# A change to a kernel

A Trainium2 kernel in raw Bass. Each change is traced through the code before it is run; then its result is given, and at the end why.

## The inputs

The reference program's inputs, by name, type and shape:

~~~text
x: float32 [3125, 256]
src: int32 [53125]
dst: int32 [53125]
L0_gnn_W1: float32 [256, 256]
L0_gnn_b1: float32 [256]
L0_gnn_W2: float32 [256, 256]
L0_gnn_b2: float32 [256]
L0_ffn_Wr: float32 [256, 8]
L0_ffn_br: float32 [8]
L0_ffn_ln_g: float32 [8, 256]
L0_ffn_ln_b: float32 [8, 256]
L0_ffn_W1: float32 [8, 256, 1024]
L0_ffn_b1: float32 [8, 1024]
L0_ffn_W2: float32 [8, 1024, 256]
L0_ffn_b2: float32 [8, 256]
L1_gnn_W: float32 [8, 256, 32]
L1_gnn_a: float32 [8, 160]
L1_ffn_gate_w: float32 [256, 16]
L1_ffn_gate_b: float32 [16]
L1_ffn_w1: float32 [16, 256, 512]
L1_ffn_b1: float32 [16, 512]
L1_ffn_w2: float32 [16, 512, 256]
L1_ffn_b2: float32 [16, 256]
L1_ffn_gamma: float32 [256]
L1_ffn_beta: float32 [256]
~~~

## The kernel

This version passes the check below. Parts that the changes do not touch are left out, as marked.

~~~python
import concourse.bass as bass
from concourse import mybir
from contextlib import ExitStack
F32 = mybir.dt.float32
BF16 = mybir.dt.bfloat16
FP16 = mybir.dt.float16
I32 = mybir.dt.int32
ALU = mybir.AluOpType
ACT = mybir.ActivationFunctionType
AX = mybir.AxisListType.X
P = 128
N, D, E = 3125, 256, 53125
# ... lines 13 to 18 stand in the diff
Q = (E + NT * (P - 1)) // P
HALF = 10
SLOTS = 2 * HALF
PAIRS = SLOTS // 2
# ... lines 23 to 25 left out
QP = -(-Q // 16) * 16
NOWHERE = QP * P
MID = N // 2
HEADS, HD = 8, 32
# ... lines 30 to 38 left out
ROWG = EC // 4
TOP = 2
FEW = 4
LAYERS = (dict(name="L0", experts=8, hidden=1024), dict(name="L1", experts=16, hidden=512))
for layer in LAYERS:
    layer["blocks"] = (TOP * N + layer["experts"] * (P - 1)) // P
class Names:
    whole = ExitStack()
    def __init__(self, nc, stage):
        self.nc, self.stage, self.ctx, self.sems = nc, stage, ExitStack(), []
# ... lines 49 to 54 left out
                def _(pool):
                    for one in self.sems:
                        pool.sem_clear(one)
        return self.ctx.__exit__(*error)
    def sb(self, name, shape, dt=F32):
        return self.ctx.enter_context(self.nc.sbuf_tensor(f"{self.stage}_{name}", shape, dt))
    def ps(self, name, dt=F32):
        return self.ctx.enter_context(self.nc.psum_tensor(f"{self.stage}_{name}", [P, 512], dt))
    def gather_sem(self, name):
        return Names.whole.enter_context(self.nc.semaphore(f"{self.stage}_{name}"))
    def sem(self, name):
        self.sems.append(self.ctx.enter_context(self.nc.semaphore(f"{self.stage}_{name}")))
        return self.sems[-1]
def rows(dram, t0, t1):
    return dram[t0 * P:t1 * P, :].rearrange("(t p) d -> p t d", p=P)
# ... lines 70 to 74 left out
def tile_of(x, t):
    return x[:, bass.ds(t, 1), :].rearrange("p t d -> p (t d)")
class Norm:
    GROUP = 5
    MINE = 3
    def __init__(self, m, tag):
# ... lines 81 to 96 left out
    def count(self, nc, x, t):
# ... lines 98 to 132 left out
def constants(nc, c):
    with Names(nc, "const") as m:
        count = m.sb("count", [P, QP], I32)
# ... lines 136 to 164 left out
            def _(ve):
                ve.wait_ge(made, 2)
                nc.vector.tensor_copy(c["count_f"][:, :], count[:, 0:P])
                nc.vector.tensor_copy(c["count_h"][:, :], count[:, :])
                nc.vector.tensor_copy(c["count_b"][:, :], count[:, 0:P])
                nc.vector.tensor_copy(c["lane_f"][:, :], lane[:, :])
                ve.wait_ge(made, 9)
                nc.vector.tensor_copy(c["before_b"][:, :], c["before"][:, :])
                nc.vector.tensor_copy(c["ones_b"][:, :], c["ones"][:, :]).then_inc(copied, 1)
                ve.wait_ge(copied, 1)
def sort_edges(nc, c, e, o, src, dst, low_d):
    tile_f, low_f, dst_f, pos_q, pos_r = o["tile_f"], o["low_f"], o["dst_f"], o["pos_q"], o["pos_r"]
    with Names(nc, "sort") as m:
# ... lines 178 to 187 left out
        prior = m.sb("prior", [P, (EC + 1) * BINS])
        pos = m.sb("pos", [P, EC])
# ... lines 190 to 195 left out
        tiles = m.sb("tiles", [P, DEPTH, PIECE * BINS], BF16)
# ... lines 197 to 209 left out
        filled, loaded, low_ready, low_out = m.sem("filled"), m.sem("loaded"), m.sem("low_ready"), m.sem("low_out")
        rows_ready, turned, cols_ready = m.sem("rows_ready"), m.sem("turned"), m.sem("cols_ready")
# ... lines 212 to 220 left out
        end, act_same = m.sem("end"), m.sem("act_same")
        tick = m.sem("tick")
        prior_v = prior[:, :].rearrange("p (c t) -> p c t", t=BINS)
        full = E - 3 * ROWG * P
        with nc.Block() as block:
# ... lines 226 to 320 left out
            def _(pe):
# ... lines 322 to 341 left out
                total = prior_v[:, EC, :]
                nc.tensor.matmul(ps_x[:, 0:BINS], c["ones"][:, :], total, start=True, stop=True)
                nc.tensor.matmul(ps_x[:, BINS:2 * BINS], c["before"][:, :], total, start=True, stop=True)
# ... lines 345 to 433 left out
                nc.vector.tensor_copy(e["tiles"][:, :], tile_i[:, 0:Q:PACK])
# ... lines 435 to 438 left out
                    nc.vector.tensor_tensor(e["tiles"][:, :], e["tiles"][:, :], tile_i[:, j:Q:PACK], ALU.bitwise_or)
                    ve.drain()
                def compare(piece, s):
                    nc.vector.tensor_scalar(lane_hot[:, s, :], low_b[:, s, :], c["lane_f"][:, 0:1], None, ALU.is_equal).then_inc(lane_ready, 1)
# ... lines 443 to 482 left out
def place_edges(nc, c, e, o, slot_d):
    tile_f, low_f, dst_f, pos_q, pos_r = o["tile_f"], o["low_f"], o["dst_f"], o["pos_q"], o["pos_r"]
    with Names(nc, "place") as m:
# ... lines 486 to 492 left out
        empty_ready, place_ready, dst_ready, src_ready, placed, all_placed = (
            m.sem(n) for n in ("empty_ready", "place_ready", "dst_ready", "src_ready", "placed", "all_placed"))
        slots_ready, slots_turned, rows_kept, rows_out, end, tick = (
            m.sem(n) for n in ("slots_ready", "slots_turned", "rows_kept", "rows_out", "end", "tick"))
        groups = [(g, min(P, QP - g * P)) for g in range(-(-QP // P))]
        with nc.Block() as block:
            @block.sync
            def _(sp):
                sp.wait_ge(rows_kept, 1)
                for g, n in groups:
                    sp.dma_start(slot_d[g * P:g * P + n, :], slot_rows[0:n, g, :]).then_inc(rows_out, 16)
                sp.wait_ge(rows_out, 16 * len(groups))
# ... lines 505 to 525 left out
            def _(pool):
                with pool.Fori(0, EC // PLACES) as i:
                    for g in range(PLACES // SOME):
                        mine = slice(g * SOME, (g + 1) * SOME)
                        pool.wait_ge(place_ready, PLACES * i + SOME * (g + 1))
                        pool.wait_ge(placed, PLACES * i + SOME * (g + 1))
                        pool.sem_inc(tick, 1)
                        nc.gpsimd.tensor_tensor(src_hot[:, mine, :], lane_of[:, mine, :],
                                                low_f[:, bass.ds(PLACES * i + SOME * g, SOME)].unsqueeze(2).to_broadcast([P, SOME, P]),
                                                ALU.mult).then_inc(src_ready, 1)
            @block.scalar
            def _(act):
                with act.Fori(0, EC // PLACES) as i:
                    for s in range(PLACES):
                        k = PLACES * i + s
                        act.wait_ge(place_ready, k + 1)
                        act.wait_ge(placed, k + 1)
                        act.sem_inc(tick, 1)
                        nc.scalar.activation(dst_hot[:, s, :], lane_of[:, s, :], ACT.Copy, scale=dst_f[:, bass.ds(k, 1)]).then_inc(dst_ready, 1)
            @block.tensor
            def _(pe):
# ... lines 547 to 549 left out
                pe.sem_inc(placed, PLACES)
                with pe.Fori(0, EC // PLACES) as i:
                    for s in range(PLACES):
# ... lines 553 to 558 left out
                        nc.tensor.matmul(ps_src[:, 0:QP], src_hot[:, s, :], chunk_hot[:, s, :], start=False, stop=False).then_inc(placed, 1)
                nc.tensor.matmul(ps_dst[:, 0:QP], nothing[:, 0:P], nothing[:, :], start=False, stop=True)
                nc.tensor.matmul(ps_src[:, 0:QP], nothing[:, 0:P], nothing[:, :], start=False, stop=True).then_inc(all_placed, 1)
                pe.wait_ge(slots_ready, 1)
                for g, n in groups:
# ... lines 564 to 575 stand in the diff
        self.tick = m.sem("project_tick")
    def over_tiles(self, eng, step, tiles=NT):
        with eng.Fori(0, tiles // 2) as i:
            for s in range(2):
# ... lines 580 to 582 left out
    def tensor(self, nc, pe, ident, weight):
        pe.sem_inc(self.product, 2)
        pe.sem_inc(self.turn_done, 2)
        def turn(t, s):
            pe.wait_ge(self.brought, t + 1)
# ... lines 588 to 592 left out
        def multiply(t, s):
            pe.wait_ge(self.copied, 2 + t + 1)
            pe.wait_ge(self.used, t + 1)
# ... lines 596 to 599 left out
            last.then_inc(self.product, 1)
# ... lines 601 to 606 left out
    def scalar(self, nc, act, keep=None):
        act.sem_inc(self.copied, 2)
        def copy(t, s):
            act.wait_ge(self.turn_done, 2 + t + 1)
            act.wait_ge(self.product, t + 1)
            act.sem_inc(self.tick, 1)
            nc.scalar.activation(self.turned[:, s, :], self.turned_ps[s][:, 0:self.chunks * P], ACT.Copy).then_inc(self.copied, 1)
        def store(t, s):
            act.wait_ge(self.product, 2 + t + 1)
            act.sem_inc(self.tick, 1)
            nc.scalar.activation(keep(t), self.out_ps[s][:, 0:self.width], ACT.Copy).then_inc(self.used, 1)
# ... lines 618 to 620 left out
        act.sem_inc(self.used, 2)
        def step(t, s):
            copy(t + 1, 1 - s)
            store(t, s)
        copy(0, 0)
        self.over_tiles(act, step, NT - 1)
        store(NT - 1, (NT - 1) % 2)
# ... lines 628 to 634 stand in the diff
        def fetch(t, s):
            self.fetch(ve, bring, t, s)
        ve.sem_inc(self.used, 2)
        def finish(t, s):
            ve.wait_ge(self.product, 2 + t + 1)
            ve.sem_inc(self.tick, 1)
            use(t, self.out_ps[s][:, 0:self.width]).then_inc(self.used, 1)
# ... lines 642 to 649 left out
def first_norm(nc, x_in, x, z_d):
    with Names(nc, "norm0") as m:
        z = m.sb("z", [P, NT, D])
        norm = Norm(m, "ln")
        cleared, loaded, normed, stored = m.sem("cleared"), m.sem("loaded"), m.sem("normed"), m.sem("stored")
        with nc.Block() as block:
            @block.sync
            def _(sp):
                sp.wait_ge(cleared, 1)
                load_nodes(sp, x, x_in, loaded)
                sp.wait_ge(normed, 2)
                sp.dma_start(rows(z_d, 0, NT), z[:, :, :]).then_inc(stored, 16)
                sp.wait_ge(stored, 16)
            @block.vector
            def _(ve):
                nc.vector.memset(x[:, NT - 1, :], 0.0).then_inc(cleared, 1)
                ve.wait_ge(loaded, 32)
                norm.vector(nc, ve, x, z, normed)
                ve.wait_ge(stored, 16)
            @block.scalar
            def _(act):
                norm.scalar(nc, act, x, z, normed)
class Gather:
    def __init__(self, m, width, ordered=False):
        self.rows = m.sb("rows", [P, SLOTS, width])
        self.index = m.sb("index", [P, SLOTS], I32)
        self.index_ready = m.sem("index_ready")
        self.width = width
        self.landed = [(m.sem if ordered else m.gather_sem)(f"landed{p}") for p in range(PAIRS)]
        self.freed = m.sem("freed")
        self.tick = m.sem("gather_tick")
    def pool(self, nc, pool, e, table):
        with pool.Fori(0, Q // SLOTS) as i:
            for h in range(2):
                pool.wait_ge(self.freed, 2 * i + h + 1)
                pool.sem_inc(self.tick, 1)
                nc.gpsimd.tensor_copy(self.index[:, h * HALF:(h + 1) * HALF],
                                      e["slot_dst"][:, bass.ds(SLOTS * i + h * HALF, HALF)]).then_inc(self.index_ready, 1)
                pool.wait_ge(self.index_ready, 2 * i + h + 1)
                pool.sem_inc(self.tick, 1)
                for s in range(h * HALF, (h + 1) * HALF):
                    pool.indirect_dma_start(out=self.rows[:, s, :], out_offset=None, in_=table[:, :],
                                            in_offset=bass.IndirectOffsetOnAxis(ap=self.index[:, s:s + 1], axis=0)).then_inc(self.landed[s // 2], 16)
    def load(self, sp, saved_d, i):
        for h in range(2):
            sp.wait_ge(self.freed, 2 * i + h + 1)
            for p in range(h * HALF // 2, (h + 1) * HALF // 2):
                mine = slice(2 * p % HALF * self.width, (2 * p % HALF + 2) * self.width)
                sp.dma_start(self.rows[:, 2 * p:2 * p + 2, :].rearrange("p s w -> p (s w)"),
                             saved_d[bass.ds(2 * i + h, 1), :, mine].rearrange("o p w -> p (o w)")).then_inc(self.landed[p], 16)
def tiles_of(nc, engine, e, part, count):
    per = count // PACK
    packed = nc.values_load_multi_w_load_instructions(e["tiles"][0:1, bass.ds(part * per, per)], engines=[engine],
                                                      min_val=0, max_val=2 ** (BITS * PACK) - 1)[1]
    return [((v >> BITS * j) & 2 ** BITS - 1).with_bounds(min_val=0, max_val=NT - 1) for v in packed for j in range(PACK)]
def aggregate(nc, stage, c, e, table, width, acc, slots, weight=None, saved_d=None):
    blocks = slots.shape[0] // P
    out_width = HROW if weight is not None else D
    banks = HALF // 2
    turns = Q // SLOTS
    with Names(nc, stage) as m:
# ... lines 711 to 717 stand in the diff
            m.sem(n) for n in ("apart", "pick_ready", "scaled_ready", "summed", "added", "weighed", "tick"))
        with nc.Block() as block:
            def scale(pool):
                with pool.Fori(0, turns) as i:
                    for p in range(PAIRS):
                        pool.wait_ge(g.landed[p], 16 * i + 16)
                        pool.sem_inc(tick, 1)
                        nc.gpsimd.tensor_tensor(scaled[:, 2 * p:2 * p + 2, 0:D].rearrange("p s (h d) -> p s h d", d=HD),
                                                g.rows[:, 2 * p:2 * p + 2, 0:D].rearrange("p s (h d) -> p s h d", d=HD),
                                                weight[:, bass.ds((PAIRS * i + p) * 2 * HEADS, 2 * HEADS)].rearrange("p (s h) -> p s h", h=HEADS).unsqueeze(3).to_broadcast([P, 2, HEADS, HD]),
                                                ALU.mult).then_inc(scaled_ready, 1)
            @block.sync
            def _(sp):
                def fill(block):
                    sp.dma_start(slots[bass.ds(block * P, P), :], blank[:, :]).then_inc(zeroed, 16)
# ... lines 733 to 740 left out
                sp.wait_ge(zeroed, 16 * blocks)
            @block.gpsimd
            def _(pool):
                if weight is None:
                    g.pool(nc, pool, e, table)
                else:
                    scale(pool)
# ... lines 748 to 789 left out
                def add(k, s, tile):
                    column = nc.snap(tile * HROW, engines=[nc.vector.engine], min_val=0, max_val=(NT - 1) * HROW)
                    mine = acc[:, bass.ds(column, out_width)]
                    ve.wait_ge(summed, k + 1)
                    ve.wait_ge(added, banks + k)
                    ve.sem_inc(tick, 1)
                    nc.vector.tensor_tensor(mine, mine, ps[s % banks][:, 0:out_width], ALU.add).then_inc(added, 1)
# ... lines 797 to 804 left out
def mean_layer(nc, c, e, a, x, z_d, acc):
    with Names(nc, "mean") as m:
# ... lines 807 to 809 left out
        per = m.sb("per", [P, NT])
        project = Project(m, 2 * KD, D)
        loaded, z_in, end = m.sem("loaded"), m.sem("z_in"), m.sem("end")
        with nc.Block() as block:
            @block.sync
            def _(sp):
                sp.dma_start(z[:, :, :], rows(z_d, 0, NT)).then_inc(z_in, 16)
                for j, name in enumerate(("L0_gnn_W1", "L0_gnn_W2")):
                    sp.dma_start(w[:, j * KD:(j + 1) * KD, :], a[name].rearrange("(k p) o -> p k o", p=P)).then_inc(loaded, 16)
                for j, name in enumerate(("L0_gnn_b1", "L0_gnn_b2")):
                    sp.dma_start(bias[:, j, :], a[name].partition_broadcast(P)).then_inc(loaded, 16)
            @block.vector
            def _(ve):
# ... lines 823 to 825 left out
                ve.wait_ge(loaded, 64)
# ... lines 827 to 833 left out
                def bring(t, place):
                    nc.vector.tensor_copy(place[:, 0:D], tile_of(z, t))
                    return nc.vector.tensor_scalar(place[:, D:2 * D], acc[:, bass.ds(t * HROW, D)], per[:, bass.ds(t, 1)], None, ALU.mult)
                ve.wait_ge(z_in, 16)
                ve.sem_inc(end, 1)
                project.vector(ve, bring, use)
                ve.drain().then_inc(end, 1)
            @block.scalar
            def _(act):
                project.scalar(nc, act)
            @block.tensor
            def _(pe):
                pe.wait_ge(loaded, 64)
                project.tensor(nc, pe, c["ident"][:, :], lambda j: w[:, j, :])
def route(nc, layer, c, a, x, r, w, gate, gate_bias, z_d, xs_d, again):
    EX, NB, H, tag = layer["experts"], layer["blocks"], layer["hidden"], layer["name"]
    low = f"{tag}_ffn_W" if tag == "L0" else f"{tag}_ffn_w"
    with Names(nc, f"route{tag}") as m:
        z = m.sb("z", [P, NT, D])
# ... lines 853 to 859 stand in the diff
        rank = m.sb("rank", [P, EX])
        valid = m.sb("valid", [P, NT])
        best = m.sb("best", [P, TOP, NT])
        first = m.sb("first", [P, NT])
        taken = m.sb("taken", [P, NT, EX])
        hot = m.sb("hot", [P, TOP, NT, EX], BF16)
        before = m.sb("before", [P, TOP, NT, EX], BF16)
        column = m.sb("column", [P, 1 + TOP * NT, EX])
        size_i = m.sb("size_i", [P, EX], I32)
        size_f = m.sb("size_f", [P, EX])
        ends = m.sb("ends", [P, EX])
        base = m.sb("base", [P, EX])
        zeros = m.sb("zeros", [P, TOP * NT])
# ... lines 873 to 880 stand in the diff
        tables, hot_ready, summed, spread, away, pos_ready = m.sem("tables"), m.sem("hot_ready"), m.sem("summed"), m.sem("spread"), m.sem("away"), m.sem("pos_ready")
        place_ready, sent = m.sem("place_ready"), [m.gather_sem(f"sent{s}") for s in range(FEW)]
        kept, tick = m.sem("kept"), m.sem("tick")
        z_done = 1 if z_d is not None else 0
        with nc.Block() as block:
            @block.sync
            def _(sp):
                sp.dma_start(gate_w[:, :, :], gate.rearrange("(k p) e -> p k e", p=P)).then_inc(loaded, 16)
                sp.dma_start(gate_b[:, :], gate_bias.partition_broadcast(P)).then_inc(loaded, 16)
                for ex in range(EX):
                    sp.dma_start(w["first"][:, ex * KD * H:(ex + 1) * KD * H].rearrange("p (k h) -> p k h", h=H),
                                 a[low + "1"][ex].rearrange("(k p) h -> p k h", p=P)).then_inc(w["landed"], 16)
                    sp.dma_start(w["second"][:, ex * H // P * D:(ex + 1) * H // P * D].rearrange("p (k d) -> p k d", d=D),
                                 a[low + "2"][ex].rearrange("(k p) d -> p k d", p=P)).then_inc(w["landed"], 16)
                if z_d is not None:
                    sp.wait_ge(normed, 2)
                    sp.dma_start(rows(z_d, 0, NT), z[:, :, :]).then_inc(kept, 16)
                    sp.wait_ge(kept, 16)
            @block.scalar
            def _(act):
                norm.scalar(nc, act, x, z, normed)
                project.scalar(nc, act)
                if again:
                    act.wait_ge(var_again, 1)
                    nc.scalar.activation(again_root[:, :], again_scale[:, :], ACT.Sqrt).then_inc(rooted_again, 1)
                act.wait_ge(spread, 1)
                nc.scalar.activation(r["weight"][:, 1, :], first[:, :], ACT.Exp).then_inc(away, 1)
            @block.tensor
            def _(pe):
                pe.wait_ge(loaded, 32)
                project.tensor(nc, pe, c["ident"][:, :], lambda j: gate_w[:, j, :])
                pe.wait_ge(hot_ready, 1)
                for k in range(TOP):
                    chosen = hot[:, k, :, :].rearrange("p t e -> p (t e)")
                    nc.tensor.matmul(before_ps[k][:, 0:NT * EX], c["before_b"][:, :], chosen, start=True, stop=True)
                    last = nc.tensor.matmul(total_ps[k][:, 0:NT * EX], c["ones_b"][:, :], chosen, start=True, stop=True)
                last.then_inc(summed, 1)
            @block.vector
            def _(ve):
# ... lines 920 to 933 left out
                nc.vector.tensor_scalar(rank[:, :], c["count_f"][:, 0:EX], -1.0, float(EX), ALU.mult, ALU.add)
# ... lines 935 to 955 left out
                nc.vector.tensor_scalar(first[:, :], r["weight"][:, 1, :], 1.0, None, ALU.add)
# ... lines 957 to 959 left out
                nc.vector.tensor_tensor(r["weight"][:, 1, :], r["weight"][:, 1, :], r["weight"][:, 0, :], ALU.mult)
# ... lines 961 to 982 left out
                    nc.vector.scalar_tensor_tensor(owner_f[:, :], c["count_f"][0:1, 0:NB], ends[0:1, ex:ex + 1], owner_f[:, :], ALU.is_ge, ALU.add)
# ... lines 984 to 986 left out
                nc.vector.tensor_scalar(r["owner"][:, 0:NB], owner_f[:, :], float(EX - 1), None, ALU.min)
                flat = [P, TOP * NT, EX]
# ... lines 989 to 991 left out
                nc.vector.tensor_tensor(prior, prior, base[:, :].unsqueeze(1).to_broadcast(flat), ALU.add)
                ve.drain()
                nc.vector.tensor_tensor(prior, prior, hot[:, :, :, :].rearrange("p k t e -> p (k t) e"), ALU.mult)
# ... lines 995 to 1012 stand in the diff
                with ve.Fori(1, NT // FEW) as i:
                    for s in range(FEW):
                        ve.wait_ge(sent[s], 32 * i)
                        ve.sem_inc(tick, 1)
                        bring(FEW * i + s, s)
                ve.wait_ge(sent[0], 32 * (NT // FEW))
                bring(NT - 1, 0)
                ve.wait_ge(place_ready, NT)
            @block.gpsimd
            def _(pool):
                nc.gpsimd.memset(valid[:, :], 1.0).then_inc(tables, 1)
                pool.wait_ge(tables, 1)
                nc.gpsimd.affine_select(out=valid[:, :], in_=valid[:, :], compare_op=ALU.is_gt, fill=0.0, base=N,
                                        pattern=[[-P, NT]], channel_multiplier=-1).then_inc(tables, 1)
# ... lines 1027 to 1033 stand in the diff
                        pool.sem_inc(tick, 1)
                        send(s, P)
                pool.wait_ge(place_ready, NT)
                pool.sem_inc(tick, 1)
                send(0, TAIL)
                for s in range(FEW):
                    pool.wait_ge(sent[s], 32 * (NT // FEW + (1 if s == 0 else 0)))
def experts(nc, layer, c, a, r, w, xs_d, ys_d):
    EX, NB, H, tag = layer["experts"], layer["blocks"], layer["hidden"], layer["name"]
    HC = H // P
    scaled = tag == "L0"
    func = ACT.Gelu if scaled else ACT.Relu
    w1_all, w2_sb, b1, b2 = w["first"], w["second"], a[f"{tag}_ffn_b1"], a[f"{tag}_ffn_b2"]
    with Names(nc, f"experts{tag}") as m:
        w1_sb = m.sb("w1", [P, 2, KD * H])
# ... lines 1049 to 1055 stand in the diff
        banks = HC // 4
        turn_ps = [m.ps(f"turn_ps{s}") for s in range(2)]
        hid_ps = [[m.ps(f"hid_ps{s}{q}") for q in range(banks)] for s in range(2)]
        out_ps = [m.ps(f"out_ps{s}") for s in range(2)]
        w_in = m.sem("w_in")
# ... lines 1061 to 1068 stand in the diff
            def _(sp):
                sp.dma_start(b1_sb[:, :], b1.rearrange("p e c -> p (e c)")).then_inc(w_in, 16)
                sp.dma_start(b2_sb[:, :], b2.rearrange("e d -> (e d)").partition_broadcast(P)).then_inc(w_in, 16)
                if scaled:
# ... lines 1073 to 1090 stand in the diff
            def _(pe):
                def turn(b, s, count):
                    pe.wait_ge(x_in[s], 16 * count)
                    pe.wait_ge(ready, b + 1)
                    pe.sem_inc(tick, 1)
                    for k in range(KD):
                        last = nc.tensor.transpose(turn_ps[s][:, k * P:(k + 1) * P], xb[:, s, k * P:(k + 1) * P], c["ident"][:, :])
                    last.then_inc(turned, 1)
                def hide(b, s):
                    pe.wait_ge(w1_ready, b + 1)
                    pe.wait_ge(ready, 2 + b + 1)
                    pe.wait_ge(acted, (b + 1) * banks)
                    pe.sem_inc(tick, 1)
                    for hc in range(HC):
# ... lines 1105 to 1108 left out
                        if hc % 4 == 3:
                            last.then_inc(hidden, 1)
                def finish(b, s):
                    ex = pe.value_load(r["owner"][0:1, bass.ds(b, 1)], min_val=0, max_val=EX - 1)
                    pe.wait_ge(acted, (2 + b + 1) * banks)
                    pe.wait_ge(done, b + 1)
# ... lines 1115 to 1118 left out
                    last.then_inc(product, 1)
                pe.sem_inc(product, 2)
# ... lines 1121 to 1134 left out
            def _(act):
                act.sem_inc(acted, 2 * banks)
                act.wait_ge(w_in, loads)
                with act.Fori(0, NB // 2) as i:
                    for s in range(2):
                        b = 2 * i + s
                        ex = act.value_load(r["owner"][0:1, bass.ds(b, 1)], min_val=0, max_val=EX - 1)
                        act.wait_ge(product, b + 1)
                        act.sem_inc(tick, 1)
                        for q in range(banks):
                            act.wait_ge(hidden, b * banks + q + 1)
# ... lines 1146 to 1150 left out
                            last.then_inc(acted, 1)
            @block.vector
            def _(ve):
                def scale(b, s, lagging):
                    ve.wait_ge(turned, 2 + b + 1)
                    if lagging:
# ... lines 1157 to 1162 stand in the diff
                        return
                    for k in range(KD):
                        last = nc.vector.tensor_scalar(xT[:, s, k, :], turn_ps[s][:, k * P:(k + 1) * P], ln[:, 0, bass.ds(ex * KD + k, 1)],
                                                       ln[:, 1, bass.ds(ex * KD + k, 1)], ALU.mult, ALU.add)
                    last.then_inc(ready, 1)
# ... lines 1168 to 1177 stand in the diff
                ve.wait_ge(w["landed"], 16 * 2 * EX)
                scale(0, 0, False)
                scale(1, 1, False)
                scale(2, 0, True)
# ... lines 1182 to 1184 left out
                with ve.Fori(1, NB // 2 - 1) as i:
                    for s in range(2):
                        scale(2 * i + s + 2, s, True)
                        shift(2 * i + s, s, i)
                for s in range(2):
                    shift(NB - 2 + s, s, NB // 2 - 1)
def combine(nc, layer, r, ys_d, target, after):
# ... lines 1192 to 1217 stand in the diff
                if extra:
                    extra.before(ve)
                def add(t, s, n, turn):
                    ve.wait_ge(landed[s], turn)
                    ve.sem_inc(tick, 1)
                    mine = target[0:n, bass.ds(t, 1), :].rearrange("p t d -> p (t d)")
                    for k in range(TOP):
                        nc.vector.scalar_tensor_tensor(mine, ys[0:n, s, k, :], r["weight"][0:n, k, bass.ds(t, 1)], mine, ALU.mult, ALU.add).then_inc(used if k == TOP - 1 else first, 1)
                        if k < TOP - 1:
                            ve.wait_ge(first, t + 1)
                            ve.sem_inc(tick, 1)
                    if extra:
                        ve.wait_ge(used, FEW + t + 1)
                        ve.sem_inc(tick, 1)
# ... lines 1232 to 1239 stand in the diff
                ve.drain().then_inc(end, 1)
            if extra:
                extra.rest(block)
class Finish:
    GROUP = 5
    def __init__(self, nc, m, a, x, z, z_d, out):
        self.nc, self.a, self.x, self.z, self.z_d, self.out = nc, a, x, z, z_d, out
        self.affine = m.sb("affine", [P, 2, D])
        self.norm = Norm(m, "ln")
        self.loaded, self.normed, self.total, self.stored = m.sem("loaded"), m.sem("normed"), m.sem("total"), m.sem("stored")
        self.groups = [slice(g, g + self.GROUP) for g in range(0, NT, self.GROUP)]
    def before(self, ve):
        nc, x = self.nc, self.x
        ve.wait_ge(self.loaded, 48)
        nc.vector.tensor_tensor(x[:, :, :], x[:, :, :], self.affine[:, 1, :].unsqueeze(1).to_broadcast([P, NT, D]), ALU.add)
    def each(self, t):
        self.norm.count(self.nc, self.z, t)
    def vector(self, ve):
        nc, x, z = self.nc, self.x, self.z
        self.norm.moments(nc, ve)
        for n, tiles in enumerate(self.groups):
            ve.wait_ge(self.normed, n + 1)
            nc.vector.tensor_tensor(z[:, tiles, :], z[:, tiles, :], self.affine[:, 0, :].unsqueeze(1).to_broadcast([P, self.GROUP, D]), ALU.mult)
# ... lines 1263 to 1269 stand in the diff
            for tiles in self.groups:
# ... lines 1271 to 1287 stand in the diff
    with Names(nc, "heads") as m:
        z = m.sb("z", [P, NT, D])
        norm = Norm(m, "ln")
        w = m.sb("w", [P, KD, WIDTH])
        scaled = m.sb("scaled", [P, 2, KD, D])
# ... lines 1293 to 1301 left out
        project = Project(m, KD, WIDTH)
        line_ready, turned = m.sem("line_ready"), m.sem("turned")
        loaded, normed, tick, w_ready, rounded, left, row_ready, stored = (
            m.sem(n) for n in ("loaded", "normed", "tick", "w_ready", "rounded", "left", "row_ready", "stored"))
        groups = [slice(g, g + G) for g in range(0, NT, G)]
        def by_head(ap):
            return ap.rearrange("p (h d) -> p h d", d=HD)
        with nc.Block() as block:
            @block.sync
            def _(sp):
                sp.dma_start(w[:, :, 0:D], a["L1_gnn_W"].rearrange("(k p) o -> p k o", p=P)).then_inc(loaded, 16)
                sp.dma_start(att[:, :, :, :].rearrange("p h f d -> p (h f d)"), a["L1_gnn_a"].rearrange("h f -> (h f)").partition_broadcast(P)).then_inc(loaded, 16)
                for n, tiles in enumerate(groups):
                    sp.wait_ge(row_ready, n + 1)
                    sp.dma_start(rows(h_d, tiles.start, tiles.stop), row[:, tiles, 0:HROW]).then_inc(stored, 16)
                sp.wait_ge(stored, 16 * len(groups))
            @block.gpsimd
            def _(pool):
                pool.wait_ge(normed, 2)
                pool.sem_inc(tick, 1)
                project.pool(pool, lambda t, place: nc.gpsimd.tensor_copy(place, tile_of(z, t)))
            @block.scalar
            def _(act):
                norm.scalar(nc, act, x, z, normed)
                project.scalar(nc, act, lambda t: tile_of(row, t))
                for n, tiles in enumerate(groups):
                    act.wait_ge(project.used, 2 + tiles.stop)
                    nc.scalar.activation(split[:, tiles, 0, 0:D], row[:, tiles, 0:D], ACT.Copy).then_inc(rounded, 1)
                    for part in range(2):
                        act.wait_ge(left, 2 * n + part + 1)
                        nc.scalar.activation(split[:, tiles, 1 + part, 0:D], rest[:, part, :, :], ACT.Copy).then_inc(rounded, 1)
            @block.tensor
            def _(pe):
                pe.wait_ge(line_ready, 1)
                flat = line[:, :, :, :, :].rearrange("p j f h d -> p (j f h d)")
                for j in range(2 * KD):
                    last = nc.tensor.transpose(coef_ps[:, j:j + 1], flat[:, j * P:(j + 1) * P], c["ident"][0:1, 0:1])
                last.then_inc(turned, 1)
                pe.wait_ge(w_ready, 1)
                project.tensor(nc, pe, c["ident"][:, :], lambda j: w[:, j, :])
# ... lines 1342 to 1385 left out
def scores(nc, c, e, split, h_d, saved_d, slot_d, coef, score):
# ... lines 1387 to 1389 left out
    W = PARTS * HEADS
    with Names(nc, "scores") as m:
# ... lines 1392 to 1399 left out
        total = m.sb("total", [P, HALF, HEADS])
# ... lines 1401 to 1404 left out
        minus_ready, staged, diffed, absed, sized, joined, multiplied, reduced, kept, summed, tick = (
# ... lines 1406 to 1423 left out
            def _(pool):
                g.pool(nc, pool, e, h_d)
# ... lines 1426 to 1501 left out
                    nc.vector.tensor_scalar(minus[:, f, :], lanes[:, f, :], c["lane_f"][:, 0:1], -1.0, ALU.is_equal, ALU.mult).then_inc(minus_ready, 1)
# ... lines 1503 to 1553 left out
def edge_softmax(nc, c, e, score):
    W = QP * HEADS
    BLK = W // P
    with Names(nc, "softmax") as m:
        slope = m.sb("slope", [P, W])
        node_h = m.sb("node_h", [P, W])
        turned = m.sb("turned", [P, W])
# ... lines 1561 to 1566 left out
        whole = m.sb("whole", [P, QP])
# ... lines 1568 to 1570 left out
        lin, named, moved, scanned, topped, bounded, exped, end = (
            m.sem(n) for n in ("lin", "named", "moved", "scanned", "topped", "bounded", "exped", "end"))
        G = BLK // 4
        emptied = [m.sem(f"emptied{s}") for s in range(2)]
        blocks = [slice(g * 512, (g + 1) * 512) for g in range(G)]
# ... lines 1576 to 1609 left out
            def _(act):
                nc.scalar.activation(node_h[:, :].rearrange("p (q h) -> p q h", h=HEADS), e["slot_node"][:, :].unsqueeze(2).to_broadcast([P, QP, HEADS]), ACT.Copy).then_inc(named, 1)
                act.sem_inc(emptied[1], 1)
                for n in range(1, len(copies), 2):
                    act.wait_ge(moved, n + 1)
                    if n > 3 * G:
                        act.wait_ge(scanned, 1)
                    nc.scalar.activation(copies[n], ps[1][:, 0:copies[n].shape[1]], ACT.Copy).then_inc(emptied[1], 1)
                act.wait_ge(bounded, 1)
                nc.scalar.activation(score[:, :], score[:, :], ACT.Exp).then_inc(exped, 1)
# ... lines 1620 to 1685 left out
def attend(nc, x, acc):
    with Names(nc, "attend") as m:
        per = m.sb("per", [P, NT, HEADS])
        end = m.sem("end")
        acc_v = acc[:, :].rearrange("p (t d) -> p t d", d=HROW)
        with nc.Block() as block:
            @block.vector
            def _(ve):
# ... lines 1694 to 1697 left out
                for hd in range(HEADS):
                    mine = acc_v[:, :, hd * HD:(hd + 1) * HD]
                    nc.vector.tensor_tensor(mine, mine, per[:, :, hd].unsqueeze(2).to_broadcast([P, NT, HD]), ALU.mult)
                ve.drain()
                nc.vector.tensor_tensor(x[:, :, :], x[:, :, :], acc_v[:, :, 0:D], ALU.add).then_inc(end, 1)
                ve.wait_ge(end, 1)
# ... lines 1704 to 1711 stand in the diff
        with Names(nc, f"weights{tag}") as k:
            w = dict(first=k.sb("w1", [P, EX * KD * H]), second=k.sb("w2", [P, EX * H // P * D]), landed=k.sem("landed"))
            route(nc, layer, c, a, x, r, w, gate, bias, z_d, xs_d, first)
            experts(nc, layer, c, a, r, w, xs_d, ys_d)
        if first:
            combine(nc, layer, r, ys_d, x, None)
# ... lines 1718 to 1721 left out
def build(nc, a, out):
    with Names.whole, Names(nc, "all") as keep:
        def dram(name, shape, dt=F32):
            return nc.dram_tensor(name, shape, dt, kind="Internal").ap()
        sb = keep.sb
        c = dict(ident=sb("ident", [P, P]), before=sb("before", [P, P]), ones=sb("ones", [P, P]), before_b=sb("before_b", [P, P], BF16), ones_b=sb("ones_b", [P, P], BF16),
                 count_f=sb("count_f", [P, P]), lane_f=sb("lane_f", [P, 1]), by_head=sb("by_head", [P, 3 * HEADS]))
        e = dict(degree=sb("degree", [P, NT]), tiles=sb("tiles", [1, Q // PACK], I32),
# ... lines 1730 to 1736 stand in the diff
            z_d = dram("z_gnn0", [NR, D])
            first_norm(nc, a["x"], x, z_d)
            with Names(nc, "edges") as k:
                o = dict(low_f=k.sb("low_f", [P, EC]), dst_f=k.sb("dst_f", [P, EC]), pos_q=k.sb("pos_q", [P, EC]),
                         pos_r=k.sb("pos_r", [P, EC]), tile_f=k.sb("tile_f", [P, QP]))
                sort_edges(nc, c, e, o, a["src"], a["dst"], dram("low_lanes", [EC, P], BF16))
# ... lines 1743 to 1782 left out
~~~

## The check

Each version is built for the chip and then run in the instruction-level simulator with its race detector on. The run must end, and the outputs must be finite and agree with the reference within bounds. A version can fail by a data race, a semaphore race, a deadlock, NaN or inf, wrong values, a read of memory that it has not written, or a refusal by the build. The simulator fills memory that was never written with NaN and refuses most reads of bytes that still belong to an earlier tile.

## Change 1, to the kernel above

~~~diff
--- before.py
+++ after.py
@@ -13,6 +13,8 @@
 KD = D // P
 NT = -(-N // P)
 TAIL = N - (NT - 1) * P
+TAGS = 2
+XROW = D + TAGS
 NR = NT * P
 BINS = NT + 1
 EC = -(-E // P)
@@ -564,12 +566,12 @@
                     last = nc.tensor.transpose(ps_x[0:n, g * P:(g + 1) * P], e["slot_src"][:, g * P:g * P + n], c["ident"][:, :])
                 last.then_inc(slots_turned, 1)
 class Project:
-    def __init__(self, m, chunks, width):
+    def __init__(self, m, chunks, width, staged=None):
         self.chunks, self.width = chunks, width
         self.turned_ps = [m.ps(f"turned_ps{s}") for s in range(2)]
         self.out_ps = [m.ps(f"out_ps{s}") for s in range(2)]
         self.turned = m.sb("turned", [P, 2, chunks * P])
-        self.staged = m.sb("staged", [P, 2, chunks * P])
+        self.staged = m.sb("staged", [P, 2, chunks * P]) if staged is None else staged
         self.brought = m.sem("brought")
         self.turn_done, self.copied = m.sem("turn_done"), m.sem("copied")
         self.product, self.used = m.sem("product"), m.sem("used")
@@ -628,7 +630,7 @@
     def fetch(self, eng, bring, t, s):
         eng.wait_ge(self.turn_done, t + 1)
         eng.sem_inc(self.tick, 1)
-        bring(t, self.staged[:, s, :]).then_inc(self.brought, 1)
+        bring(t, self.staged[:, s, 0:self.chunks * P]).then_inc(self.brought, 1)
     def pool(self, pool, bring):
         self.over_tiles(pool, lambda t, s: self.fetch(pool, bring, t, s))
     def vector(self, ve, bring, use):
@@ -711,7 +713,7 @@
         g = Gather(m, width, weight is not None)
         pick = m.sb("pick", [P, 2, HALF, P])
         scaled = m.sb("scaled", [P, SLOTS, HROW]) if weight is not None else None
-        blank = m.sb("blank", [P, D])
+        blank = m.sb("blank", [P, XROW])
         cleared, zeroed = m.sem("cleared"), m.sem("zeroed")
         ps = [m.ps(f"ps{i}") for i in range(banks)]
         apart, pick_ready, scaled_ready, summed, added, weighed, tick = (
@@ -853,7 +855,9 @@
         norm = Norm(m, "ln")
         again_scale = m.sb("again_scale", [P, NT])
         again_root = m.sb("again_root", [P, NT])
-        leaving = m.sb("leaving", [P, 2, D])
+        places = m.sb("places", [P, FEW, XROW])
+        tags = m.sb("tags", [P, NT, TAGS])
+        pos = m.sb("pos", [P, NT, TOP], I32)
         gate_w = m.sb("gate_w", [P, KD, EX])
         gate_b = m.sb("gate_b", [P, EX])
         logits = m.sb("logits", [P, NT, EX])
@@ -873,8 +877,7 @@
         owner_f = m.sb("owner_f", [1, NB])
         pos_f = m.sb("pos_f", [P, TOP, NT])
         index = m.sb("index", [P, FEW, TOP], I32)
-        project = Project(m, KD, EX)
-        places = [leaving[:, s, :] for s in range(2)] + [project.staged[:, s, :] for s in range(2)]
+        project = Project(m, KD, EX, places)
         before_ps = [m.ps(f"before_ps{k}") for k in range(2)]
         total_ps = [m.ps(f"total_ps{k}") for k in range(2)]
         loaded, normed, var_again, rooted_again = (m.sem(n) for n in ("loaded", "normed", "var_again", "rooted_again"))
@@ -995,18 +998,23 @@
                 ve.drain()
                 nc.vector.tensor_reduce(pos_f[:, :, :].rearrange("p k t -> p (k t)"), prior, AX, ALU.add)
                 ve.drain()
-                nc.vector.tensor_copy(r["pos"][:, :, :], pos_f[:, :, :].rearrange("p k t -> p t k")).then_inc(pos_ready, 1)
+                nc.vector.tensor_copy(tags[:, :, 1], pos_f[:, 1, :])
+                nc.vector.tensor_scalar(tags[:, :, 0], c["count_f"][:, 0:NT], float(P), c["lane_f"][:, 0:1], ALU.mult, ALU.add)
+                ve.drain()
+                nc.vector.tensor_scalar(tags[:, :, 0], tags[:, :, 0], float(TOP), float(TOP), ALU.mult, ALU.add)
+                nc.vector.tensor_copy(pos[:, :, :], pos_f[:, :, :].rearrange("p k t -> p t k")).then_inc(pos_ready, 1)
                 if again:
                     ve.wait_ge(rooted_again, 1)
                     nc.vector.reciprocal(again_scale[:, :], again_root[:, :])
                 ve.wait_ge(pos_ready, 1)
                 ve.drain()
                 def bring(t, s):
-                    nc.vector.tensor_copy(index[:, s, :], r["pos"][:, bass.ds(t, 1), :].rearrange("p t k -> p (t k)"))
+                    nc.vector.tensor_copy(index[:, s, :], pos[:, bass.ds(t, 1), :].rearrange("p t k -> p (t k)"))
+                    nc.vector.tensor_copy(places[:, s, D:XROW], tags[:, bass.ds(t, 1), :].rearrange("p t k -> p (t k)"))
                     if again:
-                        op = nc.vector.tensor_scalar(places[s], tile_of(z, t), again_scale[:, bass.ds(t, 1)], None, ALU.mult)
+                        op = nc.vector.tensor_scalar(places[:, s, 0:D], tile_of(z, t), again_scale[:, bass.ds(t, 1)], None, ALU.mult)
                     else:
-                        op = nc.vector.tensor_copy(places[s], tile_of(z, t))
+                        op = nc.vector.tensor_copy(places[:, s, 0:D], tile_of(z, t))
                     op.then_inc(place_ready, 1)
                 for s in range(FEW):
                     bring(s, s)
@@ -1027,7 +1035,7 @@
                 def send(s, n):
                     for k in range(TOP):
                         pool.indirect_dma_start(out=xs_d[:, :], out_offset=bass.IndirectOffsetOnAxis(ap=index[0:n, s, k:k + 1], axis=0),
-                                                in_=places[s][0:n, :], in_offset=None).then_inc(sent[s], 16)
+                                                in_=places[0:n, s, :], in_offset=None).then_inc(sent[s], 16)
                 with pool.Fori(0, NT // FEW) as i:
                     for s in range(FEW):
                         pool.wait_ge(place_ready, FEW * i + s + 1)
@@ -1049,7 +1057,10 @@
         b1_sb = m.sb("b1", [P, EX * HC])
         b2_sb = m.sb("b2", [P, EX * D])
         ln = m.sb("ln", [P, 2, EX * KD]) if scaled else None
-        xb = m.sb("xb", [P, 2, D])
+        xb = m.sb("xb", [P, 2, XROW])
+        slot = m.sb("slot", [P, NB])
+        result = m.sb("result", [P, NB], I32)
+        index = m.sb("index", [P, 2], I32)
         xT = m.sb("xT", [P, 2, KD, P])
         hT = m.sb("hT", [P, 2, HC, P])
         yb = m.sb("yb", [P, 2, D])
@@ -1061,8 +1072,8 @@
         w1_ready = m.sem("w1_ready")
         x_in = [m.sem(f"x_in{s}") for s in range(2)]
         y_out = [m.gather_sem(f"y_out{s}") for s in range(2)]
-        turned, ready, hidden, acted, product, done = (m.sem(n) for n in ("turned", "ready", "hidden", "acted", "product", "done"))
-        tick = m.sem("tick")
+        turned, addressed, ready, hidden, acted, product, done = (m.sem(n) for n in ("turned", "addressed", "ready", "hidden", "acted", "product", "done"))
+        placed, tick = m.sem("placed"), m.sem("tick")
         loads = 16 * (2 + (2 if scaled else 0))
         with nc.Block() as block:
             @block.sync
@@ -1073,18 +1084,22 @@
                     for j, name in enumerate(("L0_ffn_ln_g", "L0_ffn_ln_b")):
                         sp.dma_start(ln[:, j, :], a[name].rearrange("p e k -> p (e k)")).then_inc(w_in, 16)
                 sp.sem_inc(turned, 2)
+                sp.sem_inc(addressed, 2)
                 with sp.Fori(0, NB // 2) as i:
                     for s in range(2):
                         b = 2 * i + s
                         sp.wait_ge(turned, b + 1)
+                        sp.wait_ge(addressed, b + 1)
                         sp.dma_start(xb[:, s, :], xs_d[bass.ds(b * P, P), :]).then_inc(x_in[s], 16)
             @block.gpsimd
             def _(pool):
                 with pool.Fori(0, NB // 2) as i:
                     for s in range(2):
+                        pool.wait_ge(placed, 2 * i + s + 1)
                         pool.wait_ge(done, 2 + 2 * i + s + 1)
                         pool.sem_inc(tick, 1)
-                        pool.dma_start(ys_d[bass.ds((2 * i + s) * P, P), :], yb[:, s, :]).then_inc(y_out[s], 16)
+                        pool.indirect_dma_start(out=ys_d[:, :], out_offset=bass.IndirectOffsetOnAxis(ap=index[:, s:s + 1], axis=0),
+                                                in_=yb[:, s, :], in_offset=None).then_inc(y_out[s], 16)
                 for s in range(2):
                     pool.wait_ge(y_out[s], 16 * (NB // 2))
             @block.tensor
@@ -1157,6 +1172,8 @@
                         ve.wait_ge(hidden, (b - 1) * banks)
                     ve.sem_inc(tick, 1)
                     ex = ve.value_load(r["owner"][0:1, bass.ds(b, 1)], min_val=0, max_val=EX - 1)
+                    nc.vector.scalar_tensor_tensor(result[:, bass.ds(b, 1)], xb[:, s, D + 1:D + 2], slot[:, bass.ds(b, 1)], xb[:, s, D:D + 1],
+                                                   ALU.is_equal, ALU.add).then_inc(addressed, 1)
                     nc.vector.tensor_copy(w1_sb[:, s, :], w1_all[:, bass.ds(ex * (KD * H), KD * H)]).then_inc(w1_ready, 1)
                     if not scaled:
                         nc.vector.tensor_copy(xT[:, s, :, :].rearrange("p k t -> p (k t)"), turn_ps[s][:, 0:D]).then_inc(ready, 1)
@@ -1168,10 +1185,14 @@
                 def shift(b, s, count):
                     ex = ve.value_load(r["owner"][0:1, bass.ds(b, 1)], min_val=0, max_val=EX - 1)
                     ve.wait_ge(product, 2 + b + 1)
+                    ve.wait_ge(addressed, 2 + b + 1)
                     if count is not None:
                         ve.wait_ge(y_out[s], 16 * count)
                     ve.sem_inc(tick, 1)
+                    nc.vector.tensor_copy(index[:, s:s + 1], result[:, bass.ds(b, 1)]).then_inc(placed, 1)
                     nc.vector.tensor_tensor(yb[:, s, :], out_ps[s][:, 0:D], b2_sb[:, bass.ds(ex * D, D)], ALU.add).then_inc(done, 1)
+                nc.vector.tensor_scalar(slot[:, :], c["count_f"][:, 0:NB], float(P), c["lane_f"][:, 0:1], ALU.mult, ALU.add)
+                ve.drain()
                 ve.sem_inc(ready, 2)
                 ve.sem_inc(done, 2)
                 ve.wait_ge(w_in, loads)
@@ -1192,26 +1213,24 @@
     tag = layer["name"]
     with Names(nc, f"combine{tag}") as m:
         ys = m.sb("ys", [P, FEW, TOP, D])
-        index = m.sb("index", [P, FEW, TOP], I32)
-        index_ready, first, used, end, tick = m.sem("index_ready"), m.sem("first"), m.sem("used"), m.sem("end"), m.sem("tick")
-        landed = [m.gather_sem(f"landed{s}") for s in range(FEW)]
+        first, used, end, tick = m.sem("first"), m.sem("used"), m.sem("end"), m.sem("tick")
+        landed = [m.sem(f"landed{s}") for s in range(FEW)]
         extra = after(m) if after else None
         with nc.Block() as block:
-            @block.gpsimd
-            def _(pool):
+            @block.sync
+            def _(sp):
+                if extra:
+                    extra.load(sp)
                 def fetch(t, s, n):
-                    pool.wait_ge(used, t + 1)
-                    pool.sem_inc(tick, 1)
-                    nc.gpsimd.tensor_copy(index[:, s, :], r["pos"][:, bass.ds(t, 1), :].rearrange("p t k -> p (t k)")).then_inc(index_ready, 1)
-                    pool.wait_ge(index_ready, t + 1)
-                    pool.sem_inc(tick, 1)
-                    for k in range(TOP):
-                        pool.indirect_dma_start(out=ys[0:n, s, k, :], out_offset=None, in_=ys_d[:, :],
-                                                in_offset=bass.IndirectOffsetOnAxis(ap=index[0:n, s, k:k + 1], axis=0)).then_inc(landed[s], 16)
-                with pool.Fori(0, NT // FEW) as i:
+                    sp.wait_ge(used, t + 1)
+                    sp.dma_start(ys[0:n, s, :, :].rearrange("p k d -> p (k d)"),
+                                 ys_d[bass.ds(TOP * (P * t + 1), TOP * n), :].rearrange("(p k) d -> p (k d)", k=TOP)).then_inc(landed[s], 16)
+                with sp.Fori(0, NT // FEW) as i:
                     for s in range(FEW):
                         fetch(FEW * i + s, s, P)
                 fetch(NT - 1, 0, TAIL)
+                if extra:
+                    extra.store(sp)
             @block.vector
             def _(ve):
                 ve.sem_inc(used, FEW)
@@ -1232,8 +1251,8 @@
                         extra.each(t)
                 with ve.Fori(0, NT // FEW) as i:
                     for s in range(FEW):
-                        add(FEW * i + s, s, P, 32 * i + 32)
-                add(NT - 1, 0, TAIL, 32 * (NT // FEW) + 32)
+                        add(FEW * i + s, s, P, 16 * i + 16)
+                add(NT - 1, 0, TAIL, 16 * (NT // FEW) + 16)
                 ve.drain()
                 if extra:
                     extra.vector(ve)
@@ -1263,7 +1282,7 @@
             ve.drain()
             nc.vector.tensor_tensor(x[:, tiles, :], x[:, tiles, :], z[:, tiles, :], ALU.add).then_inc(self.total, 1)
     def rest(self, block):
-        nc, a, x, z = self.nc, self.a, self.x, self.z
+        nc, z = self.nc, self.z
         @block.scalar
         def _(act):
             self.norm.root_of_var(nc, act)
@@ -1271,17 +1290,17 @@
                 for t in range(tiles.start, tiles.stop):
                     last = self.norm.write(nc, z, z, t)
                 last.then_inc(self.normed, 1)
-        @block.sync
-        def _(sp):
-            sp.dma_start(z[:, :, :], rows(self.z_d, 0, NT)).then_inc(self.loaded, 16)
-            for j, name in enumerate(("L1_ffn_gamma", "L1_ffn_beta")):
-                sp.dma_start(self.affine[:, j, :], a[name].partition_broadcast(P)).then_inc(self.loaded, 16)
-            for n, tiles in enumerate(self.groups):
-                sp.wait_ge(self.total, n + 1)
-                full = min(tiles.stop, NT - 1)
-                sp.dma_start(rows(self.out, tiles.start, full), x[:, tiles.start:full, :]).then_inc(self.stored, 16)
-            sp.dma_start(self.out[(NT - 1) * P:N, :], x[0:TAIL, NT - 1, :]).then_inc(self.stored, 16)
-            sp.wait_ge(self.stored, 16 * (len(self.groups) + 1))
+    def load(self, sp):
+        sp.dma_start(self.z[:, :, :], rows(self.z_d, 0, NT)).then_inc(self.loaded, 16)
+        for j, name in enumerate(("L1_ffn_gamma", "L1_ffn_beta")):
+            sp.dma_start(self.affine[:, j, :], self.a[name].partition_broadcast(P)).then_inc(self.loaded, 16)
+    def store(self, sp):
+        for n, tiles in enumerate(self.groups):
+            sp.wait_ge(self.total, n + 1)
+            full = min(tiles.stop, NT - 1)
+            sp.dma_start(rows(self.out, tiles.start, full), self.x[:, tiles.start:full, :]).then_inc(self.stored, 16)
+        sp.dma_start(self.out[(NT - 1) * P:N, :], self.x[0:TAIL, NT - 1, :]).then_inc(self.stored, 16)
+        sp.wait_ge(self.stored, 16 * (len(self.groups) + 1))
 def heads(nc, c, a, x, split, h_d, coef):
     G = 5
     WIDTH = HROW + HEADS
@@ -1704,8 +1723,8 @@
 def feed_forward(nc, layer, c, a, x, xs_d, dram, out):
     tag, EX, H, NB = layer["name"], layer["experts"], layer["hidden"], layer["blocks"]
     with Names(nc, f"ffn{tag}") as m:
-        r = dict(weight=m.sb("weight", [P, TOP, NT]), pos=m.sb("pos", [P, NT, TOP], I32), owner=m.sb("owner", [1, NB], I32))
-        ys_d = dram(f"ys_{tag}", [NB * P, D])
+        r = dict(weight=m.sb("weight", [P, TOP, NT]), owner=m.sb("owner", [1, NB], I32))
+        ys_d = dram(f"ys_{tag}", [TOP * (N + 1), D])
         first = tag == "L0"
         z_d = None if first else dram(f"z_{tag}", [NR, D])
         gate, bias = (a["L0_ffn_Wr"], a["L0_ffn_br"]) if first else (a["L1_ffn_gate_w"], a["L1_ffn_gate_b"])
@@ -1730,7 +1749,7 @@
                  slot_dst=sb("slot_dst", [P, QP], I32), slot_src=sb("slot_src", [P, QP]), slot_node=sb("slot_node", [P, QP]))
         x = sb("x", [P, NT, D])
         slot_d = dram("slot_lanes", [QP, P], FP16)
-        slots = {layer["name"]: dram(f"xs_{layer['name']}", [layer["blocks"] * P, D]) for layer in LAYERS}
+        slots = {layer["name"]: dram(f"xs_{layer['name']}", [layer["blocks"] * P, XROW]) for layer in LAYERS}
         with Names(nc, "gnn0") as m:
             c.update(upto=m.sb("upto", [P, P]), count_h=m.sb("count_h", [P, QP], FP16), count_b=m.sb("count_b", [P, P], BF16))
             constants(nc, c)
~~~

### Trace

1. Hunks in order.
 - Constants: `TAGS = 2`, `XROW = D + TAGS` = 258.
 - `Project`: optional `staged` buffer; `fetch` slices `0:self.chunks * P`.
 - `aggregate`: `blank` becomes [P, 258].
 - `route`: `leaving` goes; `places` [P, 4, 258], `tags` [P, 25, 2] and a local `pos` come; `places` is passed as `staged`; `bring` and `send` use it.
 - `experts`: `xb` widens; `slot`, `result`, `index` and semaphores `addressed`, `placed` are new; the store to `ys_d` becomes a scatter.
 - `combine`: Pool gathers become SP loads; `landed` moves to `m.sem` with thresholds of 16.
 - `Finish`: its SP block splits into `load` and `store`.
 - `feed_forward`, `build`: `r["pos"]` goes; `ys_d` is [6252, 256]; the `xs` tables are 258 wide.

2. Constants. N = 3125, so NT = 25 and TAIL = 53. L0 blocks: (6250 + 1016) // 128 = 56. L1 blocks: (6250 + 2032) // 128 = 64. Both are even and at most 128, so `c["count_f"][:, 0:NB]` stays inside [P, P].

3. `Project` with shared `places`. In `route` KD = 2, so `fetch` writes `places[:, s, 0:256]` for s in 0..1, the old width. Can `bring(0, 0)` overwrite a stage that PE still reads? PE runs `project.tensor`, then waits `hot_ready`, and its last matmul increments `summed`; the positions are formed from those sums. PE matmuls complete in program order, so the transposes finished earlier. The exact `summed` wait on VectorE is in omitted lines that the change leaves alone. `heads` and `mean_layer` pass no `staged` and keep the old buffer and width.

4. Tags. `tags[:, :, 1]` takes `pos_f[:, 1, :]`, after a drain. `tags[:, :, 0]` is 128·t + p from `count_f` and `lane_f`; after another `ve.drain()` it becomes 2·(128t + p) + 2. The largest sent value is 2·3124 + 2 = 6250, exact in fp32. The Trainium skill's "VectorE: DVE Perf Modes" warns that a same-engine read after write needs more than the engine's own pipeline flush; here `ve.wait_ge(pos_ready, 1)` and an explicit `ve.drain()` precede `bring`. One immediate and one [P, 1] fp32 pointer are legal scalars.

5. `bring` and `send`. Three VectorE writes precede one increment of `place_ready`: index, tags, data. VectorE is strict FIFO, and the last instruction carries the increment, so Pool's wait covers all three. Reuse: `ve.wait_ge(sent[s], 32 * i)` with two DMAs of 16 per slot and trip. At i = 1 it needs 32, at i = 5 it needs 160, and the tail in slot 0 needs 192 = 32·6. `send(0, TAIL)` covers only 53 rows, so padding tokens leave no tag. Source rows and `xs_d` rows are both 258 elements.

6. Unsent slots of `xs_d`. `fill` writes `slots[bass.ds(block * P, P), :]` from `blank[:, :]`, now both 258 wide, so blank slots should carry tags (0, 0). The memset of `blank` is in omitted lines; a whole-buffer form would follow the new shape. That line is unseen, and the verdict cannot rest on it.

7. `result` arithmetic: (xb[D+1] == slot[b]) + xb[D]. For token n the tag is 2(n+1). Its second choice sits at the slot equal to tag 1, giving 2(n+1)+1; its first choice is in another slot, giving 2(n+1). Hence rows 2..6251 are each written once. A blank gives 0, or 1 if it is slot 0 itself. All lie inside 6252 rows. The fp32 to I32 output is integral.

8. `xb` reuse and `addressed`. SP adds 2 to `addressed`, then block b waits for `turned` and `addressed` at b + 1. b = 0 and 1 pass at once; b = 2 needs 3, meaning the transpose and tag read of block 0; b = 55 needs 56, meaning block 53's. The tag read follows `ve.wait_ge(turned, 2 + b + 1)`, and PE transposed only after `x_in[s]`. So the load has landed and the overwrite waits for both readers. Could the value 3 be reached by mixed increments? VectorE's first increment needs a load that SP issues after its own `sem_inc`, so the order is fixed.

9. Deadlock check. `scale(0)`, `scale(1)` and `scale(2)` run before `shift(0)`. The load of block 2 needs `addressed` 3, given by `scale(0)`, ahead of `scale(2)` on VectorE. In the last trip `scale(NB - 1)` needs `scale(NB - 3)`, which is also earlier. `shift(b)` waits for 2 + b + 1 after `scale(b)` has been issued. No cycle.

10. `index` and `yb` in `experts`. `shift` copies `result` column b into `index[:, s:s + 1]` after the `addressed` wait, incrementing `placed`; Pool waits `placed` b + 1 and `done` 2 + b + 1. Overwriting waits for `y_out[s]` at 16·count: block 2 needs 16, and block 54 needs 16·27 = 432. There is one DMA in flight per slot semaphore, so the full count means landing. `slot` is written before `ve.drain()`, ahead of the first `scale`.

11. Do scatters collide in `ys_d`? L0 has 7168 slots for 6250 rows, so 918 blanks target row 0 (slot 0 excepted). Blocks b − 1 and b use different `y_out` semaphores and may be in flight together; wholly blank blocks can follow one another at the end. The skill's "DMA: Bandwidth & Descriptors" says that one duplicate's data lands and that a shared queue does not order one DMA's write behind another's. This is a real unordered write pair on row 0 when neighbouring blocks both hold blanks. Does a value depend on it? `combine` begins at row `TOP * (P * t + 1)` = 2 for t = 0, so row 0 is never read. Whether the detector reports two write-only scatters meeting at run-time indices is not shown: `send` also keeps several scatters over `xs_d[:, :]` open without complaint, but with disjoint rows. This stays open as the main risk.

12. `combine` rows. t = 0 reads 2..257, t = 12 starts at 3074, t = 23 at 5890. The tail starts at 6146 and takes 106 rows, ending exactly at 6252. `(p k) d` puts token p's choices 0 and 1 together, matching `weight[:, k, t]`. Every row read was written in `experts`, whose Pool stream waits for both `y_out` totals.

13. `combine` semaphores. VectorE gives `used` 4. `fetch(4)` waits for 5, which needs `add(0)`, itself after `landed[0]` ≥ 16. So each `landed[s]` has one load outstanding, and thresholds 16, 32, ..., 96, then 112 for the tail, match. The `index_ready` waits left with their Pool block.

14. `Finish`. SP issues three loads (48), then the fetches, then `store`. VectorE adds `used` before `extra.before` waits for 48, and `total` comes after all adds. SP never waits on `total` before issuing a fetch. `rest` no longer uses `a` or `x` in its printed lines.

15. Space and names. `places` at 4128 bytes replaces 4096; `tags` adds 200 and `pos` moves from `r`; `experts` gains about 536. Growth is small and the total cannot be formed. No printed use of `r["pos"]` remains.

16. Ranking. Values, bounds, handshakes and legality close. The riskiest new access is the scatter with repeated row 0; for data it closes at `ys_d[bass.ds(TOP * (P * t + 1), TOP * n), :]`, which never reads rows 0 and 1. A race report on that dump row is the leading way to fail, with an unseen narrow memset of `blank` behind it. The forecast is a pass with that reservation.

Verdict before the run: it passes the check (chance of passing: 66 in 100).

### Result

The version failed with a data race.

~~~text
RaceCondition: Single-core race (core 0)
WRITE(ys_L0) without proper synchronization with prior op WRITE(ys_L0) that updates expertsL0_y_out0 to 432, but this WRITE only waited on expertsL0_y_out0 >= 416. Both are SDMA packets (numbered per (queue, engine) ring, over the whole run, in the order their producers registered them): prior is packets on SWDGE queue 0 (qPoolDynamic) engines 8,9,10,11,12,13,14,15 (#542 on engine 0); current is packets on SWDGE queue 0 (qPoolDynamic) engines 0,1,2,3,4,5,6,7,8,9,10,11,12,13,14,15 (#543 on engine 0): the two DMAs spray these bytes over their engines differently (or the simulator does not know w [cut]
Prior Instruction I-4210 :  PL DMACopy out=[dt.float32@ys_L0_set:[[256, 6252], [1, 256]]] in=[dt.float32@expertsL0_yb_set:[[512, 128], [1, 256]], dt.int32@expertsL0_index_set:[[2, 128], [1, 1]], R[Pool_last_index_4208]] queue=qPoolDynamic mode=Copy oob_is_err=True cce_op=AluOpType.bypass single_packet=False ant_dge_precooked=False  update:S[expertsL0_y_out0]+=16
Current Instruction I-4220 :  PL DMACopy out=[dt.float32@ys_L0_set:[[256, 6252], [1, 256]]] in=[dt.float32@expertsL0_yb_set+256:[[512, 128], [1, 256]], dt.int32@expertsL0_index_set+1:[[2, 128], [1, 1]], R[Pool_last_index_4218]] queue=qPoolDynamic mode=Copy oob_is_err=True cce_op=AluOpType.bypass single_packet=False ant_dge_precooked=False  update:S[expertsL0_y_out1]+=16
~~~

## Trying a fix

Step 11 found it: blanks in block 52 (`expertsL0_y_out0` 432) and block 53 both scatter to row 0 of `ys_L0`, ordered only to 416. Neighbouring blocks need separate dump rows; unread rows 0 and 1, chosen by `s`, keep two scatters in flight.

~~~diff
--- before.py
+++ after.py
@@ -1060,5 +1060,5 @@
         xb = m.sb("xb", [P, 2, XROW])
         slot = m.sb("slot", [P, NB])
-        result = m.sb("result", [P, NB], I32)
+        result = m.sb("result", [P, NB])
         index = m.sb("index", [P, 2], I32)
         xT = m.sb("xT", [P, 2, KD, P])
@@ -1190,5 +1190,5 @@
                         ve.wait_ge(y_out[s], 16 * count)
                     ve.sem_inc(tick, 1)
-                    nc.vector.tensor_copy(index[:, s:s + 1], result[:, bass.ds(b, 1)]).then_inc(placed, 1)
+                    nc.vector.tensor_scalar(index[:, s:s + 1], result[:, bass.ds(b, 1)], float(s), None, ALU.max).then_inc(placed, 1)
                     nc.vector.tensor_tensor(yb[:, s, :], out_ps[s][:, 0:D], b2_sb[:, bass.ds(ex * D, D)], ALU.add).then_inc(done, 1)
                 nc.vector.tensor_scalar(slot[:, :], c["count_f"][:, 0:NB], float(P), c["lane_f"][:, 0:1], ALU.mult, ALU.add)
~~~

Blanks of even blocks go to row 0 and of odd blocks to row 1. Real rows start at 2, so `ALU.max` leaves them alone. Blocks of equal parity are ordered by `y_out[s]`. Slot 0 holds the first routed row, so no blank of block 0 yields 1. The values are exact in fp32, and `owner_f` already takes the same path to I32. Repeats inside one scatter passed before this report. A fault in the unrun `combine` or in L1 could still show. Chance of passing: 84 in 100.

The patched version passed the check.

The pass confirms that separate dump rows end the reported conflict, and it keeps both scatters in flight without a new wait; the patched version was not run on a chip. It cures the fault between blocks, gives up nothing of the change, and serves L0 and L1 alike. Blanks of one block still repeat one row inside a single scatter, and nothing reads rows 0 and 1. "Neighbouring blocks need separate dump rows" is too strong, since a wait could order them too. "Slot 0 holds the first routed row" likely holds, but rests on left-out lines of `route`.

## Why change 1 failed

Two DMAs that write the same bytes need an order between them: the later one has to be issued after the earlier one is known complete, as by a wait for its full completion count. The rule comes from the message, and the Trainium skill's "DMA: Bandwidth & Descriptors" agrees that a shared queue does not supply that order. Before the change, plain stores to `bass.ds((2 * i + s) * P, P)` were disjoint, so none was needed. A chip's output should be unharmed (not run), because `combine` never reads rows 0 and 1.

The trace in hindsight. Step 11 found the place and named it the main risk, yet the forecast still leaned to a pass. It assumed that a dump row which nobody reads would be tolerated, although the check's text lists a data race as a failure of its own, with no exception for unread bytes.

The comparison with `send` over `xs_d` gave no support, because those rows are disjoint, as step 11 itself noted. The printed code was enough to show that nothing orders the pair: `pool.wait_ge(placed, 2 * i + s + 1)` and `pool.wait_ge(done, 2 + 2 * i + s + 1)` are the only waits before the scatter, and of the two `y_out` semaphores `shift` waits only on its own `y_out[s]`. Step 10 recounted those values without asking what ordered slot 0's scatter against slot 1's.

Step 16's statement that "handshakes" close contradicts the pair left open in step 11. That step also held the material for the patched version: rows 0 and 1 are both unread, one for each value of `s`.

To carry over. When a store to disjoint rows becomes a scatter that sends padding to a shared dump row, check that each scatter either is issued after every earlier one that can hit that row is known complete, as by a wait for its full completion count, or has a dump row of its own among those in flight, since this checker reports write against write even where nothing reads the bytes.
